# A change to a kernel

A Trainium2 kernel in raw Bass. Each change is traced through the code before it is run; then its result is given, and at the end why.

## The inputs

From the reference program:

~~~python
kernel_name = 'mk_gnn_resnorm_d4_gnn_r32_e98fc3'
~~~

The reference program's inputs, by name, type and shape:

~~~text
x: float32 [50000, 128]
src: int32 [25000]
dst: int32 [25000]
edge_weight: float32 [25000]
L0_gnn_Wm: float32 [257, 128]
L0_gnn_bm: float32 [128]
L0_gnn_W1: float32 [256, 128]
L0_gnn_b1: float32 [128]
L0_gnn_W2: float32 [128, 128]
L0_gnn_b2: float32 [128]
L1_gnn_W_src: float32 [3, 128, 128]
L1_gnn_W_dst: float32 [3, 128, 128]
L1_gnn_att: float32 [3, 128]
L1_gnn_bias: float32 [3, 128]
L2_gnn_weight: float32 [128, 256]
L2_gnn_bias: float32 [128]
L3_gnn_W1: float32 [128, 128]
L3_gnn_as1: float32 [4, 32]
L3_gnn_ad1: float32 [4, 32]
L3_gnn_b1: float32 [128]
L3_gnn_W2: float32 [128, 128]
L3_gnn_as2: float32 [4, 32]
L3_gnn_ad2: float32 [4, 32]
L3_gnn_b2: float32 [128]
L3_gnn_W3: float32 [128, 512]
L3_gnn_as3: float32 [4, 128]
L3_gnn_ad3: float32 [4, 128]
L3_gnn_b3: float32 [128]
~~~

## The kernel

This version passes the check below. Parts that the changes do not touch are left out, as marked.

~~~python
import concourse.bass as bass
from concourse import mybir
from contextlib import ExitStack
F32 = mybir.dt.float32
I32 = mybir.dt.int32
U8 = mybir.dt.uint8
BF16 = mybir.dt.bfloat16
ALU = mybir.AluOpType
ACT = mybir.ActivationFunctionType
P = 128
N, E = 50000, 25000
CH = 512
TILES = CH // P
DL, EL = 4, 5
NCH = -(-N // (CH * DL)) * DL
ECH = -(-E // (CH * EL)) * EL
NP, EP = NCH * CH, ECH * CH
DIT, EIT = NCH // DL, ECH // EL
NT = EP // P
RP = NT // 2
TAB = NP + EP
# ... lines 22 to 27 left out
CREDIT = 2 * EL
ENGINES = 5
STOP = 99
DEBUG = ()
class Stage:
    def __init__(self, sem):
        self.sem = sem
# ... lines 35 to 46 stand in the diff
        def sb(name, shape, dt=F32):
            return ctx.enter_context(nc.sbuf_tensor(name, shape, dt))
        def sem(name):
            return ctx.enter_context(nc.semaphore(name))
        def dram(name, shape, dt=F32):
            kind = "ExternalOutput" if name in dbg else "Internal"
            return nc.dram_tensor(name, shape, dt, kind=kind).ap()
        node_row = dram("node_row", [NP, 1], I32)
        table = [None] + [dram(f"table{i}", [TAB, P]) for i in range(1, 8)]
# ... lines 56 to 58 left out
        work = sb("work", [P, EP + 4 * EL * CH])
# ... lines 60 to 66 left out
        def rows(buf):
            return buf.rearrange("p (j f) -> p j f", j=TILES)
# ... lines 69 to 87 left out
        mats = {nm: sb(nm, [P, P]) for nm in
                "Wd0 Ws0 W1a W1b W2 Wz gS0 gS1 gS2 gD0 gD1 gD2 gB0 gB1 gB2 Wa Wx V1 V2 q0 q1 q2 q3 V3m".split()}
        c = {nm: sb("c_" + nm, [P, 1]) for nm in "bm b1 bz gb0 gb1 gb2 att0 att1 att2 natt0 natt1 natt2 vb1 vb2".split()}
        bc = {"gb2": sb("bc_gb2", [P, P])}
        bias3 = {nm: sb("bias_" + nm, [PARTS * 32, P], BF16) for nm in "b2 l2 b3".split()}
        ones3 = sb("ones3", [PARTS * 32, P], BF16)
        ww = sb("ww", [1, P])
        asd = {k: sb(f"asd{k}", [P, 2 * HEADS]) for k in (1, 2, 3)}
        src8 = {k: sb(f"src8{k}", [P, 2 * HEADS]) for k in (1, 2, 3)}
        dst8 = {k: sb(f"dst8{k}", [P, 2 * HEADS]) for k in (1, 2, 3)}
        block_mask = sb("block_mask", [P, HEADS])
        st = sb("st", [P, EL, TILES, 6])
        mv = sb("mv", [P, EL, TILES, 2])
        sd = sb("sd", [P, EL, TILES])
# ... lines 102 to 107 stand in the diff
        frow = sb("frow", [1, 2 * NT])
        erow = sb("erow", [1, 2 * NT + 2])
        ccol = sb("ccol", [RP, 4])
        def tmp(i):
            return work[0:RP, EP + i * 2 * P:EP + (i + 1) * 2 * P]
        T = {nm: tmp(i) for i, nm in enumerate("e s d f b t m w c u di dm".split())}
        bank = [ctx.enter_context(nc.psum_tensor(f"bank{i}", [P, CH], F32)) for i in range(8)]
        def stages(text):
            return {nm: Stage(sem(nm)) for nm in text.split()}
        all_stages = []
        def stage_set(prefix, text):
# ... lines 119 to 131 stand in the diff
        GA = stage_set("g_", "idx pre a self b la lb e row stored")
        LA = stage_set("l_", "idx gT a e row stored")
        CA = stage_set("c_", "g h t v relu r rows state")
        CM = stage_set("m_", "idx g t v c stored")
        C3 = stage_set("h_", "g h sum t v carry z")
        TL = stage_set("t_", "o y xt x r g state idx")
        s_spread = sem("spread")
# ... lines 139 to 146 left out
        def lane_sems(name, lanes):
            return [sem(f"{name}{l}") for l in range(lanes)]
        s_z = lane_sems("z_loaded", DL)
        s_zo = lane_sems("dense_store", DL)
        s_in = lane_sems("load", EL)
# ... lines 152 to 158 left out
        s_sync = sem("sync_step")
        s_zg, s_zs = sem("x_gathered"), sem("x_stored")
        s_settle, s_cz = sem("vector_step"), sem("carry_cleared")
        s_st = lane_sems("store", EL)
        block = ctx.enter_context(nc.Block())
        def at(it, lane):
# ... lines 165 to 167 left out
        def num(use, it, lane):
            return use * ECH + it * EL + lane
        def turn(use, it, per=1):
# ... lines 171 to 174 left out
        def end_phase(eng, last=False):
            phase_no[eng.engine] = phase_no.get(eng.engine, 0) + 1
            eng.drain().then_inc(s_phase, 1)
            if not last:
                eng.wait_ge(s_phase, ENGINES * phase_no[eng.engine])
                eng.nop()
        def settle(eng, s):
            eng.sem_inc(s, 1)
# ... lines 183 to 186 left out
        def rows4(src, mat, dst):
            for j in range(TILES):
                ins = nc.tensor.matmul(dst[:, j * P:(j + 1) * P], src[:, j * P:(j + 1) * P], mat[:, :],
                                       start=True, stop=True)
            return ins
        def bias_rows(nm, dst):
            four = bias3[nm][:, :].unsqueeze(1).to_broadcast([PARTS * 32, TILES, P])
            nc.tensor.matmul(dst.rearrange("p (j f) -> p j f", j=TILES), ones3[:, :], four, start=True, stop=False)
        def rows4_add(src, mat, dst, stop):
            for j in range(TILES):
                ins = nc.tensor.matmul(dst[:, j * P:(j + 1) * P], src[:, j * P:(j + 1) * P], mat[:, :],
                                       start=False, stop=stop and j == TILES - 1)
            return ins
# ... lines 200 to 230 left out
        for nm, v in (("b2", a["L0_gnn_b2"]), ("l2", a["L2_gnn_bias"]), ("b3", a["L3_gnn_b3"])):
# ... lines 232 to 241 left out
        def setup_sync(sp):
            for dst, src in col_loads:
                sp.dma_start(dst, src).then_inc(s_const, 16)
            with nc.allow_non_contiguous_dma(reason="1024 elements of the last layer's attention vectors"):
                for dst, src in loads:
                    sp.dma_start(dst, src).then_inc(s_w, 16)
            with sp.Fori(0, 5) as it:
                for l in range(2):
                    sp.wait_ge(s_mask, mask_stage.done(it * 2 + l) - 2)
# ... lines 251 to 254 left out
        def chain(eng, s):
            n = [0]
            def link(ins):
                n[0] += 1
                ins.then_inc(s, 1)
                eng.wait_ge(s, n[0])
            return link
        def setup_vector(dve):
            v = nc.vector
            link = chain(dve, s_dve)
            dve.sem_inc(s_mask, CREDIT)
            for stage in all_stages:
                dve.sem_inc(stage.sem, CREDIT)
            for l in range(EL):
                dve.sem_inc(s_st[l], 16)
            for nm in ("t0", "f0", "y0", "stored"):
                dve.sem_inc(D[nm].sem, D[nm].per_round)
# ... lines 272 to 318 left out
            link(v.tensor_tensor(mats["V3m"][:, :], mats["q0"][:, :], mats["q1"][:, :], ALU.add))
            link(v.tensor_tensor(mats["V3m"][:, :], mats["V3m"][:, :], mats["q2"][:, :], ALU.add))
            link(v.tensor_tensor(mats["V3m"][:, :], mats["V3m"][:, :], mats["q3"][:, :], ALU.add))
# ... lines 322 to 326 left out
            link(v.tensor_copy(mats["Wx"][:, :], turned[:, P:2 * P]))
            v.tensor_copy(tcol[:, 0:1], tcol[:, 1:2]).then_inc(s_set, 1)
            dve.wait_ge(s_setp, 2)
            b3 = bank[3]
# ... lines 331 to 345 left out
        def setup_tensor(pe):
# ... lines 347 to 355 left out
            b3 = bank[3]
# ... lines 357 to 371 left out
        def setup_pool(pool):
# ... lines 373 to 377 left out
            g.iota(slot_row, pattern=[[P, NT]], base=NP, channel_multiplier=1).then_inc(s_seta, 1)
            g.iota(node_iota, pattern=[[1, NP // P]], base=0, channel_multiplier=NP // P).then_inc(s_seta, 1)
# ... lines 380 to 383 left out
        def map_pool(pool):
# ... lines 385 to 417 left out
            for i, (cols, target) in enumerate(((src_col, staged), (dst_col, own[0]))):
                with pool.Fori(0, EIT) as it:
# ... lines 420 to 423 left out
                    settle(pool, s_dsc)
                    for l in range(EL):
                        for j in range(TILES):
                            pool.indirect_dma_start(rows(B[l])[:, j, :], None, a["x"],
                                                    bass.IndirectOffsetOnAxis(ap=idx[l][:, j:j + 1], axis=0))\
                                .then_inc(s_zg, 16)
                    pool.wait_ge(s_zg, it * (16 * EL * TILES) + 16 * EL * TILES * (1 + i * EIT))
                    settle(pool, s_dsc)
                    for l in range(EL):
                        pool.dma_start(slot_rows(target, at(it, l)), rows(B[l])).then_inc(s_zs, 16)
                    pool.wait_ge(s_zs, it * (16 * EL) + 16 * EL * (1 + i * EIT))
# ... lines 435 to 563 stand in the diff
                last.then_inc(LN["out"].sem, 1)
        def over_rows(vec):
# ... lines 566 to 601 stand in the diff
                for f, lag in free:
                    pool.wait_ge(f.sem, f.done(n - lag))
                    settle(pool, s_dsc)
                nc.gpsimd.tensor_copy(IDX[par][l][:, :], cols[:, bass.ds(it * (EL * TILES) + l * TILES, TILES)])\
                  .then_inc(stage.sem, 1)
                pool.wait_ge(stage.sem, stage.done(n))
                settle(pool, s_dsc)
                for j in range(TILES):
                    pool.indirect_dma_start(rows((into or GG)[par][l])[:, j, :], None, source,
# ... lines 611 to 613 left out
        def gathered(eng, phase, k, i2, par, l):
            before = sum(dmas("gathered", *p) for p in FULL_ORDER[:FULL_ORDER.index((phase, k))])
            eng.wait_ge(s_gather[par][l], i2 * (16 * TILES) + (16 * before * (EIT // 2) + 16 * TILES))
        def wait_chunk(eng, stage, n):
            eng.wait_ge(stage.sem, stage.done(n))
        def spread_mask(e0):
            return same[:, bass.ds(e0 + 1, CH)]
        def put_state(dve, src, it, l, signal):
            e0 = at(it, l)
            nc.vector.scalar_tensor_tensor(state[:, bass.ds(e0, CH)], spread_mask(e0), 0.0, src,
                                           ALU.is_equal, ALU.mult).then_inc(signal.sem, 1)
# ... lines 625 to 639 left out
        def dmas(what, phase, k):
            return {"store": {"first": 2, "scores2": 2, "scores4": 2, "combine": 1, "mean": 2},
                    "load": {"first": 1, "combine": 1, "heads": 1},
                    "load_own": {"first": 1, "combine": 2 if k == 2 else 1, "mean": 1, "heads": 2},
                    "gathered": {"scores2": TILES, "mean": TILES, "scores4": TILES}}[what].get(phase, 0)
        def landed(what, phase, k, it):
            before = sum(dmas(what, *p) for p in FULL_ORDER[:FULL_ORDER.index((phase, k))])
            per = dmas(what, phase, k)
            return it * (16 * per) + 16 * (before * EIT + per + (what == "store"))
        def rows_free(sp, phase, k, it, l):
            sp.wait_ge(s_st[l], landed("store", phase, k, it) - 16 * dmas("store", phase, k))
            settle(sp, s_sync)
        def stores_landed(sp, phase, k):
            for l in range(EL):
                sp.wait_ge(s_st[l], landed("store", phase, k, EIT - 1))
        def tail_vector(dve, k, it, into, feat, out_rows=H, res=H, par=None):
            for l in range(EL):
# ... lines 657 to 668 stand in the diff
                nc.scalar.activation(to, bank[l][:, :], ACT.Copy).then_inc(TL["x"].sem, 1)
            for l in range(EL if k in MAT_USE else 0):
                wait_chunk(act, TL["r"], num(MAT_USE[k], it, l))
                nc.scalar.activation(rows_to[l], bank[l][:, :], ACT.Copy).then_inc(TL["g"].sem, 1)
        def tail_tensor(pe, k, it, feat):
            for l in range(EL):
                wait_chunk(pe, LNS["out"], num(k, it, l))
                transpose4(H[l], bank[l]).then_inc(TL["xt"].sem, 1)
            for l in range(EL if k in MAT_USE else 0):
                wait_chunk(pe, TL["x"], num(k, it, l))
                rows4(feat[l], mats[TAILS[k]["mat"]], bank[l]).then_inc(TL["r"].sem, 1)
        def tail_sync(sp, k, it, rows_from):
            tl = TAILS[k]
            for l in range(EL):
                wait_chunk(sp, LNS["out"], num(k, it, l))
                settle(sp, s_sync)
                target, base = tl["keep"]
                sp.dma_start(slot_rows(target, at(it, l), base), rows(H[l])).then_inc(s_st[l], 16)
            for l in range(EL if k in MAT_USE else 0):
                wait_chunk(sp, TL["g"], num(MAT_USE[k], it, l))
                settle(sp, s_sync)
                sp.dma_start(slot_rows(tl["to"], at(it, l), NP), rows(rows_from[l])).then_inc(s_st[l], 16)
# ... lines 691 to 693 left out
        def first_sync(sp, use):
            with sp.Fori(0, EIT) as it:
                for l in range(EL):
                    rows_free(sp, "first", 0, it, l)
                    sp.dma_start(rows(G[l]), slot_rows(staged, at(it, l))).then_inc(s_in[l], 16)
                    sp.dma_start(rows(H[l]), slot_rows(own[0], at(it, l))).then_inc(s_in2[l], 16)
# ... lines 700 to 705 left out
        def first_tensor(pe, use):
            t = nc.tensor
            with pe.Fori(0, EIT) as it:
                for l in range(EL):
                    pe.wait_ge(s_in[l], landed("load", "first", 0, it))
                    wait_chunk(pe, TL["g"], num(0, it, l) - EL)
                    transpose4(G[l], bank[l]).then_inc(E0["gT"].sem, 1)
                for l in range(EL):
                    pe.wait_ge(s_in2[l], landed("load_own", "first", 0, it))
# ... lines 715 to 727 left out
                for l in range(EL):
                    wait_chunk(pe, E0["r"], num(0, it, l))
                    bias_rows("b2", bank[l])
                    rows4_add(A[l], mats["W2"], bank[l], True).then_inc(TL["o"].sem, 1)
                tail_tensor(pe, 0, it, A)
        def first_scalar(act, use):
            with act.Fori(0, EIT) as it:
                for l in range(EL):
                    wait_chunk(act, E0["gT"], num(0, it, l))
                    wait_chunk(act, TL["state"], num(0, it, l) - EL)
                    nc.scalar.activation(A[l], bank[l][:, :], ACT.Copy).then_inc(E0["a"].sem, 1)
# ... lines 739 to 742 left out
                for l in range(EL):
                    wait_chunk(act, E0["h"], num(0, it, l))
                    nc.scalar.activation(A[l], bank[l][:, :], ACT.Relu, bias=c["bz"][:, :]).then_inc(E0["r"].sem, 1)
# ... lines 746 to 774 left out
        def spread_done(eng, use):
            eng.wait_ge(s_spread, 2 * EIT * (use + 1))
        def scores2_sync(sp, k):
            with sp.Fori(0, EIT // 2) as i2:
                for par in range(2):
                    it = i2 * 2 + par
                    for l in range(EL):
                        gathered(sp, "scores2", k, i2, par, l)
                        settle(sp, s_sync)
                        sp.dma_start(slot_rows(staged, at(it, l)), rows(GG[par][l])).then_inc(s_st[l], 16)
                    for l in range(EL):
                        wait_chunk(sp, GA["row"], num(k, it, l))
                        settle(sp, s_sync)
                        sp.dma_start(scores[0:1, bass.ds(at(it, l), CH)], score_rows[l][0:1, :]).then_inc(s_st[l], 16)
                    for l in range(EL):
                        sp.wait_ge(s_st[l], landed("store", "scores2", k, it))
                        sp.sem_inc(GA["stored"].sem, 1)
# ... lines 792 to 819 left out
        def scores2_scalar(act, k):
            with act.Fori(0, EIT // 2) as i2:
                for par in range(2):
                    it = i2 * 2 + par
                    for l in range(EL):
                        wait_chunk(act, GA["pre"], num(k, it, l))
                        nc.scalar.activation(A[l], bank[l][:, :], ACT.Copy).then_inc(GA["a"].sem, 1)
                    for l in range(EL):
                        wait_chunk(act, GA["self"], num(k, it, l))
                        nc.scalar.activation(B[l], bank[l][:, :], ACT.Copy).then_inc(GA["b"].sem, 1)
                    for l in range(EL):
                        wait_chunk(act, GA["stored"], num(k, it, l) - EL)
                        wait_chunk(act, GA["e"], num(k, it, l))
                        nc.scalar.activation(score_rows[l][0:1, :], bank[l][0:1, :], ACT.Copy).then_inc(GA["row"].sem, 1)
        def scores2_vector(dve, k):
            spread_runs(dve, k)
            with dve.Fori(0, EIT) as it:
                for ready, buf, signal in (("a", A, "la"), ("b", B, "lb")):
                    for l in range(EL):
                        wait_chunk(dve, GA[ready], num(k, it, l))
# ... lines 840 to 855 left out
                        sp.sem_inc(LA["stored"].sem, 1)
# ... lines 857 to 1012 left out
        def split(buf, heads):
            return rows(buf) if heads == 1 else buf.rearrange("p (j f) -> p j f", j=TILES * HEADS)
# ... lines 1015 to 1066 left out
        def combine_scalar(act, k):
            with act.Fori(0, EIT) as it:
                for l in range(EL):
# ... lines 1070 to 1072 left out
                    nc.scalar.activation(B[l], A[l], ACT.Relu, bias=c[STEPS[k]["bias"]][:, :]).then_inc(CA["relu"].sem, 1)
                if k == 2:
                    tail_scalar(act, 1, it, None, None)
                else:
                    for l in range(EL):
                        wait_chunk(act, CA["r"], num(STEP_USE[k], it, l))
                        nc.scalar.activation(H[l], bank[l][:, :], ACT.Copy).then_inc(CA["rows"].sem, 1)
        def combine_tensor(pe, k):
            with pe.Fori(0, EIT) as it:
                for l in range(EL):
                    wait_chunk(pe, CA["g"], num(k, it, l))
                    wait_chunk(pe, CA["h"], num(k, it, l))
                    if k == 2:
                        wait_chunk(pe, TL["x"], num(1, it, l) - EL)
                    else:
                        wait_chunk(pe, CA["rows"], num(STEP_USE[k], it, l) - EL)
# ... lines 1089 to 1093 left out
                for l in range(EL):
                    wait_chunk(pe, CA["relu"], num(k, it, l))
                    if k == 2:
                        transpose4(B[l], bank[l]).then_inc(TL["o"].sem, 1)
                    elif STEPS[k]["mat"]:
                        rows4(B[l], mats[STEPS[k]["mat"]], bank[l]).then_inc(CA["r"].sem, 1)
# ... lines 1100 to 1105 left out
        def mean_sync(sp, k):
            with sp.Fori(0, EIT // 2) as i2:
                for par in range(2):
                    it = i2 * 2 + par
                    for l in range(EL):
                        rows_free(sp, "mean", 0, it, l)
                        sp.sem_inc(CM["stored"].sem, 1)
                        sp.dma_start(rows(H[l]), slot_rows(TAILS[2]["res"], at(it, l), TAILS[2]["base"])).then_inc(s_in2[l], 16)
# ... lines 1114 to 1120 left out
        def mean_vector(dve, k):
# ... lines 1122 to 1125 left out
            with dve.Fori(0, EIT // 2) as i2:
                for par in range(2):
# ... lines 1128 to 1132 left out
                    for l in range(EL):
                        wait_chunk(dve, CM["v"], num(0, it, l) - 1)
                        wait_chunk(dve, CM["t"], num(0, it, l))
                        v.tensor_tensor_scan(A[l], same[:, bass.ds(at(it, l), CH)], bank[l][:, :],
                                             A[(l - 1) % EL][:, CH - 1:CH], ALU.mult, ALU.add).then_inc(CM["v"].sem, 1)
                    tail_vector(dve, 2, it, GS[par], B)
        def mean_scalar(act, k):
            with act.Fori(0, EIT // 2) as i2:
                for par in range(2):
                    it = i2 * 2 + par
                    for l in range(EL):
                        wait_chunk(act, TL["r"], num(1, it, l) - EL)
                        wait_chunk(act, TL["state"], num(1, it, l) - EL)
                        nc.scalar.activation(B[l], state[:, bass.ds(at(it, l), CH)], ACT.Copy).then_inc(CM["c"].sem, 1)
                    tail_scalar(act, 2, it, B, GS[par])
        def mean_tensor(pe, k):
            with pe.Fori(0, EIT // 2) as i2:
                for par in range(2):
                    it = i2 * 2 + par
                    for l in range(EL):
                        wait_chunk(pe, CM["g"], num(0, it, l))
                        wait_chunk(pe, TL["g"], num(1, it, l) - EL)
                        transpose4(GS[par][l], bank[l]).then_inc(CM["t"].sem, 1)
                    for l in range(EL):
# ... lines 1157 to 1160 left out
                        rows4_add(B[l], mats["Wx"], bank[l], True).then_inc(TL["o"].sem, 1)
# ... lines 1162 to 1166 left out
        def heads_sync(sp, k):
            with sp.Fori(0, EIT) as it:
                for l in range(EL):
# ... lines 1170 to 1172 left out
                    wait_chunk(sp, TL["y"], num(3, it, l) - EL)
                    settle(sp, s_sync)
                    sp.dma_start(rows(G[l]), slot_rows(staged, at(it, l))).then_inc(s_in[l], 16)
                    sp.dma_start(rows(H[l]), slot_rows(table[7], at(it, l), NP)).then_inc(s_in2[l], 16)
                    sp.dma_start(rows(RES[l]), slot_rows(TAILS[3]["res"], at(it, l))).then_inc(s_in2[l], 16)
        def heads_pool(pool, k):
            first_it = 0
            def products(it, h):
                for l in range(EL):
# ... lines 1182 to 1184 left out
                    wait_chunk(pool, C3["sum"], head_num(it, h, l) - 2 * EL)
# ... lines 1186 to 1188 left out
            def scatter(it, l):
# ... lines 1190 to 1192 left out
                nc.gpsimd.tensor_copy(idx[l][:, :], last_row[:, bass.ds(it * (EL * TILES) + l * TILES, TILES)])\
                  .then_inc(TL["idx"].sem, 1)
                pool.wait_ge(TL["idx"].sem, TL["idx"].done(it * EL + l))
                settle(pool, s_dsc)
                wait_chunk(pool, LNS["out"], num(3, it, l))
# ... lines 1198 to 1217 left out
        def heads_vector(dve, k):
# ... lines 1219 to 1222 left out
            def body(it, others_before):
                for h in range(HEADS):
                    for l in range(EL):
                        n = head_num(it, h, l)
                        wait_chunk(dve, C3["g"], n)
                        wait_chunk(dve, C3["h"], n)
                        v.tensor_tensor(BH[h % 2][l], BH[h % 2][l], AH[h % 2][l], ALU.add).then_inc(C3["sum"].sem, 1)
                    for l in range(EL):
                        n = head_num(it, h, l)
                        wait_chunk(dve, C3["carry"], n - 1)
                        wait_chunk(dve, C3["z"], n - EL)
                        wait_chunk(dve, C3["t"], n)
                        v.tensor_tensor_scan(A[l], same[:, bass.ds(at(it, l), CH)], bank[l % 3][:, :],
                                             carry[:, h:h + 1], ALU.mult, ALU.add).then_inc(C3["v"].sem, 1)
                for l in range(EL):
                    wait_chunk(dve, C3["z"], head_num(it, HEADS - 1, l))
                    dve.wait_ge(s_in2[l], landed("load_own", "heads", 0, it))
                    wait_chunk(dve, LNS["out"], num(3, it, l) - EL)
                    v.tensor_tensor(SUM_ROWS[l], bank_out(3, l), RES[l], ALU.add).then_inc(TL["y"].sem, 1)
# ... lines 1242 to 1248 stand in the diff
                body(i + 1, True)
        def heads_scalar(act, k):
            with act.Fori(0, EIT) as it:
                def weigh(h):
                    for l in range(EL):
                        if h == 0:
                            act.wait_ge(s_in[l], landed("load", "heads", 0, it))
                        wait_chunk(act, C3["t"], head_num(it, h, l) - 2 * EL)
                        for j in range(TILES):
                            w = alpha[:, bass.ds(it * (EL * TILES * HEADS) + ((l * TILES + j) * HEADS + h), 1)]
                            ins = nc.scalar.activation(BH[h % 2][l][:, j * P:(j + 1) * P], G[l][:, j * P:(j + 1) * P],
                                                       ACT.Copy, scale=w)
                        ins.then_inc(C3["g"].sem, 1)
                weigh(0)
                for h in range(HEADS):
                    if h + 1 < HEADS:
                        weigh(h + 1)
                    for l in range(EL):
# ... lines 1267 to 1273 stand in the diff
                    for l in range(EL):
                        n = head_num(it, h, l)
                        wait_chunk(pe, C3["sum"], n)
                        wait_chunk(pe, C3["v"], n - 2)
                        transpose4(BH[h % 2][l], bank[l % 3]).then_inc(C3["t"].sem, 1)
                    for l in range(EL):
                        n = head_num(it, h, l)
                        wait_chunk(pe, C3["carry"], n)
                        if h == 0:
                            wait_chunk(pe, TL["y"], num(3, it, l) - EL)
                            bias_rows("b3", bank[3 + l])
                        rows4_add(A[l], mats[f"q{h}"], bank[3 + l], h == HEADS - 1).then_inc(C3["z"].sem, 1)
# ... lines 1286 to 1334 left out
        def _(pe):
# ... lines 1336 to 1339 left out
            run = dict(first=first_tensor, scores2=scores2_tensor,
                       scores4=scores4_tensor, weights=weights_tensor, combine=combine_tensor, mean=mean_tensor,
                       heads=heads_tensor)
            for i, (phase, k) in enumerate(ORDER):
                run[phase](pe, k)
                end_phase(pe, i == len(ORDER) - 1)
_WEIGHTS = ["L0_gnn_Wm", "L0_gnn_bm", "L0_gnn_W1", "L0_gnn_b1", "L0_gnn_W2", "L0_gnn_b2", "L1_gnn_W_src", "L1_gnn_W_dst",
            "L1_gnn_att", "L1_gnn_bias", "L2_gnn_weight", "L2_gnn_bias", "L3_gnn_W1", "L3_gnn_as1", "L3_gnn_ad1",
            "L3_gnn_b1", "L3_gnn_W2", "L3_gnn_as2", "L3_gnn_ad2", "L3_gnn_b2", "L3_gnn_W3", "L3_gnn_as3", "L3_gnn_ad3",
            "L3_gnn_b3"]
def kernel(**inputs):
    import numpy as _np
# ... lines 1352 to 1358 stand in the diff
    dst_all = _np.full(EP + 2, N, _np.int32)
    dst_all[0], dst_all[EP + 1] = -1, -1
    dst_all[1:E + 1] = inputs["dst"]
    ew = _np.zeros(EP, _np.float32)
    ew[:E] = inputs["edge_weight"]
    def by_tile(v):
        return _np.ascontiguousarray(v.reshape(NT, P).T)
    arrays = {"x": x, "src_col": by_tile(src), "dst_col": by_tile(dst_all[1:EP + 1]), "nxt_col": by_tile(dst_all[2:]),
              "dst_all": dst_all, "ew": ew}
    for name in _WEIGHTS:
        arrays[name] = _np.ascontiguousarray(inputs[name])
    args = {k: nc.dram_tensor("in_" + k, v.shape, mybir.dt.from_np(v.dtype), kind="ExternalInput").ap()
            for k, v in arrays.items()}
# ... lines 1372 to 1375 left out
~~~

## The check

Each version is built for the chip and then run in the instruction-level simulator with its race detector on. The run must end, and the outputs must be finite and agree with the reference within bounds. A version can fail by a data race, a semaphore race, a deadlock, NaN or inf, wrong values, a read of memory that it has not written, or a refusal by the build. The simulator fills memory that was never written with NaN and refuses most reads of bytes that still belong to an earlier tile.

## Change 1, to the kernel above

~~~diff
--- before.py
+++ after.py
@@ -35,12 +35,25 @@
     def done(self, n):
         return n + (CREDIT + 1)
 class Pass:
-    def __init__(self, sem, index, count):
-        self.sem, self.index, self.per_round = sem, index, count * DL
+    def __init__(self, sem, offsets, per_round):
+        self.sem, self.offsets, self.per_round = sem, offsets, per_round
     def done(self, it, lane):
-        return it * self.per_round + (self.per_round + self.index * DL + lane + 1)
+        return it * self.per_round + (self.per_round + self.offsets[lane])
     def done_before(self, it, lane):
-        return it * self.per_round + (self.index * DL + lane + 1)
+        return it * self.per_round + self.offsets[lane]
+EARLY, LATE = range(0, DL // 2), range(DL // 2, DL)
+GL = DL // 2
+DENSE_ORDER = [(EARLY, 1), (LATE, 4), (EARLY, 2), (LATE, 1), (EARLY, 3), (LATE, 2), (EARLY, 4), (LATE, 3)]
+def passes(sem, segments):
+    segments = [text.split() for text in segments.split("|")]
+    per_round = DL * sum(len(names) for names in segments)
+    offsets, count = {nm: {} for names in segments for nm in names}, 0
+    for lanes, segment in DENSE_ORDER:
+        for nm in segments[segment - 1]:
+            for l in lanes:
+                count += 1
+                offsets[nm][l] = count + (per_round if (lanes, segment) == (LATE, 4) else 0)
+    return {nm: Pass(sem, at, per_round) for nm, at in offsets.items()}
 def build(nc, a, out, dbg):
     ctx = ExitStack()
     with ctx:
@@ -102,6 +115,7 @@
         rs = sb("rs", [P, EL, TILES])
         carry = sb("carry", [P, HEADS])
         eps = sb("eps", [P, 1])
+        root = sb("root", [P, 1])
         score_rows = [shared[0:2 * HEADS, l * CH:(l + 1) * CH] for l in range(EL)]
         names_r = "cont contb contz contbz pre suf end".split()
         R = {nm: sb("r_" + nm, [RP, 2 * P]) for nm in names_r}
@@ -119,13 +133,10 @@
             got = {nm: Stage(sem(prefix + nm)) for nm in text.split()}
             all_stages.extend(got.values())
             return got
-        D = {}
-        for owner, text in (("tensor", "t0 m0 r0 t1 r1 t2 r2 t3 r3 t4 r4 t5 r5 t6 r6 t7 t8 r7"),
-                            ("scalar", "f0 f1 f0b xs0 f1b xs1 f0c xs2 f1c f0d p5 f1d p6 f0e x7"),
-                            ("vector", "y0 ya y1 y2 y3"), ("rows", "stored")):
-            s_pass = sem("dense_" + owner)
-            for i, nm in enumerate(text.split()):
-                D[nm] = Pass(s_pass, i, len(text.split()))
+        D = {**passes(sem("dense_tensor"), "t0 m0 r0|t1 r1 m2 r2 m3 r3|t4 r4|t5 r5 m6 r6 m7 t8 r7"),
+             **passes(sem("dense_scalar"), "f0 f1|f0b xs0 f1b xs1 f0c xs2|f1c|f0d p5 f1d p6 f0e x7"),
+             **passes(sem("dense_vector"), "y0|ya y1|y2|y3")}
+        D["stored"] = Pass(sem("dense_rows"), {l: l + 1 for l in range(DL)}, DL)
         LND = stage_set("dn_", "st var sd rs out")
         LNS = stage_set("sn_", "st var sd rs out")
         E0 = stage_set("e_", "gT a hT s m neg scan h r")
@@ -435,129 +446,170 @@
                     settle(pool, s_dsc)
         def chunk_rows(tensor, it, lane):
             return tensor[bass.ds(it * (DL * CH) + lane * CH, CH), :].rearrange("(p j) f -> p (j f)", j=TILES)
-        def norm_or_stage(eng, ready, it, l):
+        def norm_no(it, lanes, norm):
+            at = DENSE_ORDER.index((lanes, norm + 1)) + (len(DENSE_ORDER) if (lanes, norm) == (LATE, 3) else 0)
+            return it * (len(DENSE_ORDER) * GL) + at * GL
+        def norm_or_stage(eng, ready, it, lanes, l):
             if isinstance(ready, int):
-                eng.wait_ge(LND["out"].sem, LND["out"].done(it * (4 * DL) + (ready * DL + l)))
+                eng.wait_ge(LND["out"].sem, LND["out"].done(norm_no(it, lanes, ready) + l - lanes[0]))
             else:
                 eng.wait_ge(ready.sem, ready.done(it, l))
+        def dense_rounds(eng, segment, skipped):
+            for lanes, number in DENSE_ORDER:
+                if (lanes, number) == (LATE, 4):
+                    for s, n in skipped:
+                        eng.drain().then_inc(s, n)
+                else:
+                    segment(0, lanes, number)
+            with eng.Fori(0, DIT - 1) as i:
+                for lanes, number in DENSE_ORDER:
+                    segment(i if (lanes, number) == (LATE, 4) else i + 1, lanes, number)
+            segment(DIT - 1, LATE, 4)
         def dense_sync(sp):
-            def load(it):
-                for l in range(DL):
+            def load(it, lanes):
+                for l in lanes:
                     sp.dma_start(d["z"][l], chunk_rows(a["x"], it, l)).then_inc(s_z[l], 16)
-            def body(it, more):
-                if more:
-                    for l in range(DL):
+            def store(it, lanes, buf, ready, target):
+                for l in lanes:
+                    norm_or_stage(sp, ready, it, lanes, l)
+                    settle(sp, s_sync)
+                    sp.dma_start(chunk_rows(target, it, l), d[buf][l]).then_inc(s_zo[l], 16)
+            def segment(it, lanes, number):
+                if number == 1 and not isinstance(it, int):
+                    for l in lanes:
+                        sp.wait_ge(s_zo[l], it * (16 * 8))
+                        sp.sem_inc(D["stored"].sem, 1)
+                if number == 2:
+                    for l in lanes:
                         sp.wait_ge(D["y0"].sem, D["y0"].done(it, l))
                         settle(sp, s_sync)
                         sp.wait_ge(D["t0"].sem, D["t0"].done(it, l))
                         settle(sp, s_sync)
                         sp.dma_start(d["z"][l], chunk_rows(a["x"], it + 1, l)).then_inc(s_z[l], 16)
-                for buf, ready, target in (("xs0", D["xs0"], table[1]), ("xs1", D["xs1"], table[2]),
-                                           ("xs2", D["xs2"], table[3]), ("x4", 1, table[4]),
-                                           ("p5", D["p5"], table[5]), ("p6", D["p6"], table[6]),
-                                           ("x7", D["x7"], table[7]), ("xo", 3, out)):
-                    for l in range(DL):
-                        norm_or_stage(sp, ready, it, l)
-                        settle(sp, s_sync)
-                        sp.dma_start(chunk_rows(target, it, l), d[buf][l]).then_inc(s_zo[l], 16)
-                for l in range(DL):
-                    sp.wait_ge(s_zo[l], it * (16 * 8) + 16 * 8)
-                    sp.sem_inc(D["stored"].sem, 1)
-            load(0)
-            with sp.Fori(0, DIT - 1) as it:
-                body(it, True)
-            body(DIT - 1, False)
+                    store(it, lanes, "xs0", D["xs0"], table[1])
+                    store(it, lanes, "xs1", D["xs1"], table[2])
+                    store(it, lanes, "xs2", D["xs2"], table[3])
+                    store(it, lanes, "x4", 1, table[4])
+                if number == 4:
+                    store(it, lanes, "p5", D["p5"], table[5])
+                    store(it, lanes, "p6", D["p6"], table[6])
+                    store(it, lanes, "x7", D["x7"], table[7])
+                    store(it, lanes, "xo", 3, out)
+            load(0, EARLY)
+            load(0, LATE)
+            dense_rounds(sp, segment, [])
+            for l in range(DL):
+                sp.wait_ge(s_zo[l], DIT * 16 * 8)
+                sp.wait_ge(s_z[l], (DIT + 1) * 16)
         def dense_tensor(pe):
-            def t(it, buf, ready, signal, first=False):
-                for l in range(DL):
-                    n = it * DL + l
+            def second(l):
+                return bank[DL + l]
+            def t(it, lanes, buf, ready, signal, also=None, first=False):
+                for l in lanes:
                     if first:
                         pe.wait_ge(s_z[l], it * 16 + 16)
-                        pe.wait_ge(D["y3"].sem, D["y3"].done_before(it, l))
+                        pe.wait_ge(D["x7"].sem, D["x7"].done_before(it, l))
                     else:
-                        norm_or_stage(pe, ready, it, l)
+                        norm_or_stage(pe, ready, it, lanes, l)
+                    if also:
+                        pe.wait_ge(also.sem, also.done(it, l))
                     transpose4(d[buf][l], bank[l]).then_inc(D[signal].sem, 1)
-            def r(it, buf, ready, mat, signal, bias=None):
-                for l in range(DL):
+            def r(it, lanes, buf, ready, mat, signal, also=None, bias=None, to=None):
+                for l in lanes:
                     pe.wait_ge(ready.sem, ready.done(it, l))
+                    if also:
+                        pe.wait_ge(also.sem, also.done(it, l))
+                    to_bank = to(l) if to else bank[l]
                     if bias:
-                        bias_rows(bias, bank[l])
-                        rows4_add(d[buf][l], mats[mat], bank[l], True).then_inc(D[signal].sem, 1)
-                        continue
-                    rows4(d[buf][l], mats[mat], bank[l]).then_inc(D[signal].sem, 1)
-            with pe.Fori(0, DIT) as it:
-                t(it, "z", None, "t0", first=True)
-                for l in range(DL):
-                    pe.wait_ge(D["f0"].sem, D["f0"].done(it, l))
-                    nc.tensor.matmul(bank[l][:, :], mats["W1a"][:, :], d["f0"][l], start=True, stop=True)\
-                      .then_inc(D["m0"].sem, 1)
-                r(it, "f1", D["f1"], "W2", "r0", "b2")
-                t(it, "x1", 0, "t1")
-                r(it, "f0", D["f0b"], "gS0", "r1")
-                t(it, "xs0", D["xs0"], "t2")
-                r(it, "f1", D["f1b"], "gS1", "r2")
-                t(it, "xs1", D["xs1"], "t3")
-                r(it, "f0", D["f0c"], "gS2", "r3")
-                t(it, "x4", 1, "t4")
-                r(it, "f1", D["f1c"], "Wx", "r4", "l2")
-                t(it, "x5", 2, "t5")
-                r(it, "f0", D["f0d"], "V1", "r5")
-                t(it, "p5", D["p5"], "t6")
-                r(it, "f1", D["f1d"], "V2", "r6")
-                t(it, "p6", D["p6"], "t7")
-                t(it, "f0", D["f0e"], "t8")
-                r(it, "f0", D["x7"], "V3m", "r7", "b3")
+                        bias_rows(bias, to_bank)
+                        rows4_add(d[buf][l], mats[mat], to_bank, True).then_inc(D[signal].sem, 1)
+                    else:
+                        rows4(d[buf][l], mats[mat], to_bank).then_inc(D[signal].sem, 1)
+            def m(it, lanes, buf, ready, mat, signal, to=second):
+                for l in lanes:
+                    pe.wait_ge(ready.sem, ready.done(it, l))
+                    nc.tensor.matmul(to(l)[:, :], mats[mat][:, :], d[buf][l], start=True, stop=True)\
+                      .then_inc(D[signal].sem, 1)
+            def segment(it, lanes, number):
+                if number == 1:
+                    t(it, lanes, "z", None, "t0", first=True)
+                    m(it, lanes, "f0", D["f0"], "W1a", "m0", to=lambda l: bank[l])
+                    r(it, lanes, "f1", D["f1"], "W2", "r0", bias="b2")
+                if number == 2:
+                    t(it, lanes, "x1", 0, "t1")
+                    r(it, lanes, "f0", D["f0b"], "gS0", "r1")
+                    m(it, lanes, "f0", D["f0b"], "gS0", "m2")
+                    r(it, lanes, "f1", D["f1b"], "gS1", "r2", also=D["xs0"])
+                    m(it, lanes, "f1", D["f1b"], "gS1", "m3")
+                    r(it, lanes, "f0", D["f0c"], "gS2", "r3", also=D["xs1"])
+                if number == 3:
+                    t(it, lanes, "x4", 1, "t4", also=D["xs2"])
+                    r(it, lanes, "f1", D["f1c"], "Wx", "r4", bias="l2")
+                if number == 4:
+                    t(it, lanes, "x5", 2, "t5")
+                    r(it, lanes, "f0", D["f0d"], "V1", "r5")
+                    m(it, lanes, "f0", D["f0d"], "V1", "m6")
+                    r(it, lanes, "f1", D["f1d"], "V2", "r6", also=D["p5"])
+                    m(it, lanes, "f1", D["f1d"], "V2", "m7")
+                    t(it, lanes, "f0", D["f0e"], "t8", also=D["p6"])
+                    r(it, lanes, "f0", D["f0e"], "V3m", "r7", bias="b3", to=second)
+            dense_rounds(pe, segment, [(D["t0"].sem, 7 * GL)])
         def dense_scalar(act):
-            def f(it, ready, buf, signal, func=ACT.Copy, bias=None, stored=False):
-                for l in range(DL):
+            def f(it, lanes, ready, buf, signal, func=ACT.Copy, bias=None, stored=False, at=0):
+                for l in lanes:
                     act.wait_ge(ready.sem, ready.done(it, l))
                     if stored:
                         act.wait_ge(D["stored"].sem, D["stored"].done_before(it, l))
                     kw = {} if bias is None else {"bias": bias[:, :]}
-                    nc.scalar.activation(d[buf][l], bank[l][:, :], func, **kw).then_inc(D[signal].sem, 1)
-            with act.Fori(0, DIT) as it:
-                f(it, D["t0"], "f0", "f0")
-                f(it, D["m0"], "f1", "f1", ACT.Relu, c["b1"])
-                norm_scalar(act, LND, DL, it * (4 * DL))
-                f(it, D["t1"], "f0", "f0b")
-                f(it, D["r1"], "xs0", "xs0", stored=True)
-                f(it, D["t2"], "f1", "f1b", ACT.Relu, c["gb0"])
-                f(it, D["r2"], "xs1", "xs1")
-                f(it, D["t3"], "f0", "f0c", ACT.Relu, c["gb1"])
-                f(it, D["r3"], "xs2", "xs2")
-                norm_scalar(act, LND, DL, it * (4 * DL) + 1 * DL)
-                f(it, D["t4"], "f1", "f1c")
-                norm_scalar(act, LND, DL, it * (4 * DL) + 2 * DL)
-                f(it, D["t5"], "f0", "f0d")
-                f(it, D["r5"], "p5", "p5")
-                f(it, D["t6"], "f1", "f1d", ACT.Relu, c["vb1"])
-                f(it, D["r6"], "p6", "p6")
-                f(it, D["t7"], "f0", "f0e", ACT.Relu, c["vb2"])
-                f(it, D["t8"], "x7", "x7")
-                norm_scalar(act, LND, DL, it * (4 * DL) + 3 * DL)
+                    nc.scalar.activation(d[buf][l], bank[at + l][:, :], func, **kw).then_inc(D[signal].sem, 1)
+            def segment(it, lanes, number):
+                if number == 1:
+                    f(it, lanes, D["t0"], "f0", "f0")
+                    f(it, lanes, D["m0"], "f1", "f1", ACT.Relu, c["b1"])
+                if number == 2:
+                    f(it, lanes, D["t1"], "f0", "f0b")
+                    f(it, lanes, D["r1"], "xs0", "xs0", stored=True)
+                    f(it, lanes, D["m2"], "f1", "f1b", ACT.Relu, c["gb0"], at=DL)
+                    f(it, lanes, D["r2"], "xs1", "xs1")
+                    f(it, lanes, D["m3"], "f0", "f0c", ACT.Relu, c["gb1"], at=DL)
+                    f(it, lanes, D["r3"], "xs2", "xs2")
+                if number == 3:
+                    f(it, lanes, D["t4"], "f1", "f1c")
+                if number == 4:
+                    f(it, lanes, D["t5"], "f0", "f0d")
+                    f(it, lanes, D["r5"], "p5", "p5")
+                    f(it, lanes, D["m6"], "f1", "f1d", ACT.Relu, c["vb1"], at=DL)
+                    f(it, lanes, D["r6"], "p6", "p6")
+                    f(it, lanes, D["m7"], "f0", "f0e", ACT.Relu, c["vb2"], at=DL)
+                    f(it, lanes, D["t8"], "x7", "x7")
+                norm_scalar(act, LND, lanes, norm_no(it, lanes, number - 1))
+            sqrt_table()
+            dense_rounds(act, segment, [(D["f0"].sem, 6 * GL), (LND["sd"].sem, GL)])
+        def sqrt_table():
+            nc.scalar.activation(root[:, :], eps[:, :], ACT.Sqrt)
         def norm_scalar(act, LN, lanes, n0):
-            for l in range(lanes):
-                act.wait_ge(LN["var"].sem, LN["var"].done(n0 + l))
+            for l in lanes:
+                act.wait_ge(LN["var"].sem, LN["var"].done(n0 + l - lanes[0]))
                 nc.scalar.activation(sd[:, l, :], mv[:, l, :, 1], ACT.Sqrt, bias=eps[:, :])\
                   .then_inc(LN["sd"].sem, 1)
         def norm_vector(dve, LN, lanes, n0, ready, ready_sem, src, dst):
             v = nc.vector
-            for l in range(lanes):
+            for l in lanes:
                 dve.wait_ge(ready_sem, ready(l))
                 for j in range(TILES):
                     last = v.bn_stats(st[:, l, j, :], src[l][:, j * P:(j + 1) * P])
                 last.then_inc(LN["st"].sem, 1)
-            for l in range(lanes):
-                dve.wait_ge(LN["st"].sem, LN["st"].done(n0 + l))
+            for l in lanes:
+                dve.wait_ge(LN["st"].sem, LN["st"].done(n0 + l - lanes[0]))
                 settle(dve, s_settle)
                 for j in range(TILES):
                     last = v.bn_aggr(mv[:, l, j, :], st[:, l, j, :])
                 last.then_inc(LN["var"].sem, 1)
-            for l in range(lanes):
-                dve.wait_ge(LN["sd"].sem, LN["sd"].done(n0 + l))
+            for l in lanes:
+                dve.wait_ge(LN["sd"].sem, LN["sd"].done(n0 + l - lanes[0]))
                 v.reciprocal(rs[:, l, :], sd[:, l, :]).then_inc(LN["rs"].sem, 1)
-            for l in range(lanes):
-                dve.wait_ge(LN["rs"].sem, LN["rs"].done(n0 + l))
+            for l in lanes:
+                dve.wait_ge(LN["rs"].sem, LN["rs"].done(n0 + l - lanes[0]))
                 for j in range(TILES):
                     last = v.tensor_scalar(dst[l][:, j * P:(j + 1) * P], src[l][:, j * P:(j + 1) * P],
                                            mv[:, l, j, 0:1], rs[:, l, j:j + 1], ALU.subtract, ALU.mult)
@@ -566,36 +618,42 @@
             return vec[:, :].unsqueeze(1).to_broadcast([P, TILES, P])
         def dense_vector(dve):
             v = nc.vector
-            def plus(it, out_, in0, vec, ready, signal):
-                for l in range(DL):
-                    dve.wait_ge(ready.sem, ready.done(it, l))
-                    v.tensor_tensor(rows(d[out_][l]), rows(d[in0][l]), over_rows(bc[vec]), ALU.add)\
-                     .then_inc(D[signal].sem, 1)
-            def residual(it, ready, other, also, signal):
-                for l in range(DL):
+            def norm(it, lanes, number, signal, dst):
+                norm_vector(dve, LND, lanes, norm_no(it, lanes, number), lambda l: D[signal].done(it, l), D[signal].sem,
+                            d["y"], d[dst])
+            def residual(it, lanes, ready, other, also, signal, at=0):
+                for l in lanes:
                     dve.wait_ge(ready.sem, ready.done(it, l))
                     if also is None:
                         dve.wait_ge(s_z[l], it * 16 + 16)
-                        dve.wait_ge(LND["out"].sem, LND["out"].done(it * (4 * DL) + (l - DL)))
+                        dve.wait_ge(LND["out"].sem, LND["out"].done(norm_no(it, lanes, 3) - len(DENSE_ORDER) * GL + l - lanes[0]))
                     else:
-                        norm_or_stage(dve, also, it, l)
-                    v.tensor_tensor(d["y"][l], bank[l][:, :], d[other][l], ALU.add).then_inc(D[signal].sem, 1)
-            with dve.Fori(0, DIT) as it:
-                residual(it, D["r0"], "z", None, "y0")
-                norm_vector(dve, LND, DL, it * (4 * DL) + 0 * DL, lambda l: D["y0"].done(it, l), D["y0"].sem, d["y"], d["x1"])
-                plus(it, "y", "xs2", "gb2", D["xs2"], "ya")
-                for l in range(DL):
-                    dve.wait_ge(D["ya"].sem, D["ya"].done(it, l))
-                    v.scalar_tensor_tensor(d["y"][l], d["y"][l], 0.0, d["x1"][l], ALU.max, ALU.add)\
-                     .then_inc(D["y1"].sem, 1)
-                for l in range(DL):
-                    dve.wait_ge(D["stored"].sem, D["stored"].done_before(it, l))
-                    settle(dve, s_settle)
-                norm_vector(dve, LND, DL, it * (4 * DL) + 1 * DL, lambda l: D["y1"].done(it, l), D["y1"].sem, d["y"], d["x4"])
-                residual(it, D["r4"], "x4", 1, "y2")
-                norm_vector(dve, LND, DL, it * (4 * DL) + 2 * DL, lambda l: D["y2"].done(it, l), D["y2"].sem, d["y"], d["x5"])
-                residual(it, D["r7"], "x5", 2, "y3")
-                norm_vector(dve, LND, DL, it * (4 * DL) + 3 * DL, lambda l: D["y3"].done(it, l), D["y3"].sem, d["y"], d["xo"])
+                        norm_or_stage(dve, also, it, lanes, l)
+                    v.tensor_tensor(d["y"][l], bank[at + l][:, :], d[other][l], ALU.add).then_inc(D[signal].sem, 1)
+            def segment(it, lanes, number):
+                if number == 1:
+                    residual(it, lanes, D["r0"], "z", None, "y0")
+                    norm(it, lanes, 0, "y0", "x1")
+                if number == 2:
+                    for l in lanes:
+                        dve.wait_ge(D["xs2"].sem, D["xs2"].done(it, l))
+                        v.tensor_tensor(rows(d["y"][l]), rows(d["xs2"][l]), over_rows(bc["gb2"]), ALU.add)\
+                         .then_inc(D["ya"].sem, 1)
+                    for l in lanes:
+                        dve.wait_ge(D["ya"].sem, D["ya"].done(it, l))
+                        v.scalar_tensor_tensor(d["y"][l], d["y"][l], 0.0, d["x1"][l], ALU.max, ALU.add)\
+                         .then_inc(D["y1"].sem, 1)
+                    for l in lanes:
+                        dve.wait_ge(D["stored"].sem, D["stored"].done_before(it, l))
+                        settle(dve, s_settle)
+                    norm(it, lanes, 1, "y1", "x4")
+                if number == 3:
+                    residual(it, lanes, D["r4"], "x4", 1, "y2")
+                    norm(it, lanes, 2, "y2", "x5")
+                if number == 4:
+                    residual(it, lanes, D["r7"], "x5", 2, "y3", at=DL)
+                    norm(it, lanes, 3, "y3", "xo")
+            dense_rounds(dve, segment, [(D["y0"].sem, GL)] + [(LND[nm].sem, GL) for nm in ("st", "var", "rs", "out")])
         def gather4(pool, stage, cols, use, it, i2, par, source, free, into=None):
             for l in range(EL):
                 n = num(use, it, l)
@@ -657,12 +715,12 @@
                 wait_chunk(dve, TL["o"], num(k, it, l))
                 dve.wait_ge(s_in2[l], landed("load_own", *TAIL_PHASE[k], it))
                 nc.vector.tensor_tensor(into[l], bank_out(k, l), res[l], ALU.add).then_inc(TL["y"].sem, 1)
-            norm_vector(dve, LNS, EL, it * EL + k * ECH, lambda l: TL["y"].done(num(k, it, l)), TL["y"].sem, into, out_rows)
+            norm_vector(dve, LNS, range(EL), it * EL + k * ECH, lambda l: TL["y"].done(num(k, it, l)), TL["y"].sem, into, out_rows)
             for l in range(EL if k in MAT_USE else 0):
                 wait_chunk(dve, TL["x"], num(k, it, l))
                 put_state(dve, feat[l], it, l, TL["state"])
         def tail_scalar(act, k, it, feat, rows_to):
-            norm_scalar(act, LNS, EL, it * EL + k * ECH)
+            norm_scalar(act, LNS, range(EL), it * EL + k * ECH)
             for l in range(EL if k < 3 else 0):
                 wait_chunk(act, TL["xt"], num(k, it, l))
                 to = feat[l] if feat else state[:, bass.ds(at(it, l), CH)]
@@ -1242,7 +1300,7 @@
                 for l in range(EL if others_before else 0):
                     dve.wait_ge(s_out[l], it * (16 * TILES))
                     settle(dve, s_settle)
-                norm_vector(dve, LNS, EL, it * EL + 3 * ECH, lambda l: TL["y"].done(num(3, it, l)), TL["y"].sem,
+                norm_vector(dve, LNS, range(EL), it * EL + 3 * ECH, lambda l: TL["y"].done(num(3, it, l)), TL["y"].sem,
                             SUM_ROWS, OUT_ROWS)
             body(0, False)
             with dve.Fori(0, EIT - 1) as i:
@@ -1267,7 +1325,7 @@
                         wait_chunk(act, C3["v"], head_num(it, h, l))
                         nc.scalar.activation(carry[:, h:h + 1], A[l][:, CH - 1:CH], ACT.Copy)\
                           .then_inc(C3["carry"].sem, 1)
-                norm_scalar(act, LNS, EL, it * EL + 3 * ECH)
+                norm_scalar(act, LNS, range(EL), it * EL + 3 * ECH)
         def heads_tensor(pe, k):
             with pe.Fori(0, EIT) as it:
                 for h in range(HEADS):
@@ -1352,7 +1410,7 @@
     import concourse.bacc as _bacc
     from concourse.bass_utils import run_bass_kernel_spmd as _run
     nc = _bacc.Bacc("TRN2", target_bir_lowering=False, num_devices=1)
-    x = _np.zeros((NP, P), _np.float32)
+    x = _np.zeros((NP + DL * CH, P), _np.float32)
     x[:N] = inputs["x"]
     src = _np.zeros(EP, _np.int32)
     src[:E] = inputs["src"]
~~~

### Trace

1. The hunks, in order.
 - `Pass` takes an offset per lane; `DENSE_ORDER` and `passes` fix a global order of (lanes, segment).
 - New SBUF column `root` [P, 1].
 - `D` is rebuilt: the tensor list drops t2, t3, t6, t7 and gains m2, m3, m6, m7; the scalar list is unchanged; `stored` counts DL per round.
 - The dense engine programs become segments run by `dense_rounds`, skewed so that LATE segment 4 of round i runs in round i+1. Banks 4..7 are now used through `second(l)`.
 - `norm_scalar` and `norm_vector` take lane ranges; the callers pass `range(EL)`.
 - `x` gains DL*CH rows on the host.

2. Offsets. DL = 4, EARLY = 0,1, LATE = 2,3, GL = 2. For vector, segments are y0 | ya y1 | y2 | y3, so per_round = 20. The order gives E1 y0: 1,2; L4 y3: 3,4 (+20 = 23,24); E2 ya 5,6, y1 7,8; L1 y0 9,10; E3 y2 11,12; L2 ya 13,14, y1 15,16; E4 y3 17,18; L3 y2 19,20. `done` adds per_round, a credit matching `dve.sem_inc(D[nm].sem, D[nm].per_round)` for "t0", "f0", "y0", "stored". All four keys still exist. The L4 offset puts round i's late y3 in round i+1, as the program does.

3. Skipped counts in the first round. LATE 4 on tensor is t5 r5 m6 r6 m7 t8 r7: 7*GL. Scalar is f0d p5 f1d p6 f0e x7: 6*GL plus sd GL. Vector is y3: GL plus st, var, rs, out at GL each. All match. After the loop, `segment(DIT - 1, LATE, 4)` closes the last one. Each `drain().then_inc` sits on the owning engine at the position the order gives.

4. Can a drain increment be out of order with that engine's own earlier increments? A drain waits for its engine to go idle, so E1's increments land first, and later ones come after the drain.

5. `norm_no`. E1 → 0, L4 → 1 (norm 3, at 1+8), E2 → 2, L1 → 3, E3 → 4, L2 → 5, E4 → 6, L3 → 7; times 2. For LATE norm 3 of round 0: (1+8)*2 = 18, and in round 1's sequence position 1 is 16+2 = 18. It agrees. LND stages carry CREDIT = 10, `done(n)` = n+11. The skipped increments keep the count. `dense_rounds` passes `i` for LATE 4 inside the loop, where the round is i+1, so `norm_no(i, LATE, 3)` = 16i+18 = 16(i+1)+2. Consistent.
 In `residual` for y0 the wait is `norm_no(it, lanes, 3) - 16`: for EARLY it=1, 16+12-16 = 12, E4 of round 0. For LATE it=1, 16+18-16 = 18, LATE 4 of round 0, which runs in round 1 before L1. For it=0: EARLY -4 → done 7, met by credit; LATE 2 → done 13, met by the two skipped (10+2+2 = 14).

6. PE waits. `t0`, first: `x7.done_before`. x7 offsets on scalar (f0 f1 | f0b xs0 f1b xs1 f0c xs2 | f1c | f0d p5 f1d p6 f0e x7 = 15 names, per_round 60): EARLY x7 in round it-1. LATE x7's offset includes +60, so `done_before(it)` names late x7 of round it-1, run in round it. bank[l] was last read by x7 (t8); r7 goes to second(l), read by y3. Is bank l otherwise free? y0 reads bank[l] r0 in segment 1 and t1 waits norm out 0, after y0. t4 waits x4's out and xs2; r4 waits f1c; t5 waits x5's out, after y2 read bank[l]. r5 waits f0d.

7. Second bank. m2 writes second(l) after f0b. The previous reader is y3 of the earlier round (r7). Is m2 of round it ordered after it? m2 needs f0b, hence t1, hence x1's out of norm 0 in round it, which on vector's queue follows y3 of it-1 (E4 before E1; L4 before L1), and y0 waits the norm-3 out. Ordered. m3 overwrites second(l) after f1b is done (f1b read m2). m6 waits f0d, after f0c long since. m7 waits f1d, which read m6. r7 waits f0e, which read m7. r2 writes bank[l] after `also=D["xs0"]`; r3 also xs1; t4 also xs2; r6 also p5; t8 also p6. All closed.

8. Algebra. `t` transposes data; `m` is matmul(second, mats, f0) = mats.T @ f0, feature-major, the transpose of `rows4(f0, mat)`. So the transposed result equals t2 of xs0. Bias vb1, gb0 on partitions fits. `m` over 512 columns fills one bank.

9. Does f1b overwrite d["f1"] still in use? Its prior readers are r0 (E1) and now, in order, PE r0 done before y0, x1, t1. f0c writes f0 after m3 done; f0's readers r1, m2 precede m3 on PE and matmuls finish in program order. f1c writes f1 after t4, following r2 and m3. f0d after t5, following r3. f1d after m6, following r4. f0e after m7, following r5 and m6. Next f0 (round it+1) waits t0, which waits x7, hence t8; r7 also reads f0, issued after t8!

10. Is r7's read of f0 ordered before the next f0? t0 (next) is issued on PE after r7 (same lane, E4 before E1), so its completion follows r7's in program order, and f0 waits t0. Closed. Likewise f0e in flight is finished.

11. Dense sync loads. `number == 2` loads it+1 after y0 and t0 of round it; the last trip, it = DIT-1, reads row chunk DIT, hence the padded x: (NP + 2048) rows. In bounds. Waits at the end: s_z (DIT+1)*16, all loads landed. Is s_z used with a base elsewhere? map's s_zg is separate; the final count is the same lane semaphore, only dense uses printed. Does the pool's gather from `a["x"]` depend on the shape? Indices only.
 y0 and t0 are the readers of z; t0 done before y0. Two waits close it.

12. Stores. Per lane per round eight stores on s_zo: 4 in segment 2, 4 in 4. For `stored`, segment 1 with non-int it waits `it * 128` on s_zo[l]. LATE (it-1) segment 4 is issued before L1, so eight stores per round are out by then for either half. `stored.done_before(1, l)` = 5 + l; credit 4 plus increments in the order lanes 0,1 (E1), 2,3 (L1). At it=0 the credit of 4 meets 1..4. Nothing is counted that no store backs.

13. Which writes lean on `stored`? xs0 waits it on ScalarE, and xs1, xs2, p5, p6, x7 follow xs0 on that queue and in data; x4 waits on VectorE, and xo follows. The wait covers all eight stores of the lane, so each old store has landed first.

14. Could the skew make a cycle? Every engine, sync included, walks E1 L4 E2 L1 E3 L2 E4 L3. Each wait names an earlier place in that walk or an earlier stage of the same segment: t0 of E1 waits x7 of the previous E4; ScalarE's norm at the end of segment 2 waits var, which needs ya and thus xs2, issued just before. In sync, `number == 2` waits y0 and t0 of segment 1. No wait points forward. Last trip: i = 23 (DIT = 25) runs segments of round 24 and L4 of 23; then L4 of 24. All 25 rounds are covered.

15. Statistics buffers st, mv, sd, rs are indexed by lane. For one lane, a new bn_stats needs a new y. y0 waits the old norm's out directly; ya follows xs2, itself behind t1 and norm 0's out; y2 and y3 wait outs 1 and 2. mv is thus not rewritten while the older tensor_scalar reads it.

16. `sqrt_table` reads eps, already the bias of every Sqrt, and writes `root`, which no printed line reads. A one-column ACTIVATE is legal; it warms the set, since the Trainium skill on ScalarE says tables load by set. The definition of `d` and the dense call are left out, so any overlay among d buffers cannot be judged.

17. bias_rows to `second(l)` starts with start=True over all 512 columns and rows4_add accumulates with start=False in that same bank; no other group is open there. The Trainium skill on PSUM says start clears the bank's bits, and r7 is the only group in bank 4+l then.

18. Weighing: the counts, skips, bank reuse and buffer reuse all close. The riskiest new access is r7's f0 read with the next round's f0 write, closed by `act.wait_ge(ready.sem, ready.done(it, l))` on t0, whose count includes r7's increments; next is m2's write over r7's bank, closed by y0's wait on the previous norm-3 out. The forecast is a pass, with the unseen buffer layout as the residual risk.

Verdict before the run: it passes the check (chance of passing: 85 in 100).

### Result

The version deadlocked.

~~~text
DeadlockException: Deadlock detected!
simulate(): machine quiescent with 52 timeline(s) still parked — deadlock:
  core 0 I-10746: parked on SemWait { wait: SyncWait { sync_type: semaphore, id: 100, ant_name: Some("dense_tensor"), wait_mode: sem_ge_imm, wait_value: Some(1891), wait_reg: None }, receive_overhead_ns: 11 }
  core 0 I-15228: parked on SemWait { wait: SyncWait { sync_type: semaphore, id: 101, ant_name: Some("dense_scalar"), wait_mode: sem_ge_imm, wait_value: Some(1565), wait_reg: None }, receive_overhead_ns: 29 }
  core 0 I-3734: parked on SemWait { wait: SyncWait { sync_type: semaphore, id: 169, ant_name: Some("phase"), wait_mode: sem_ge_imm, wait_value: Some(10), wait_reg: None }, receive_overhead_ns: 8 }
[cut]
~~~

## Trying a fix

VectorE waits for `r7` of lane 2: LATE segment 4 of round 24 needs 24*72 + 72 + 72 + 19 = 1891 on `dense_tensor`. TensorE's `r5` waits for `f0d`, 24*60 + 60 + 60 + 5 = 1565 on `dense_scalar`. The cut message likely hides ScalarE's wait for `t5`, 1879. Each offset counts the next round's EARLY segment 1: 6, 4 and 2 increments on tensor, scalar and vector. `segment(DIT - 1, LATE, 4)` runs after the loop without that segment, so even the two `t5` reach only 72 + 25*72 + 2 = 1874. ScalarE never writes `f0d`, and all engines stall; "phase" at 10 only waits for them. The new `dense_rounds` set this off. A repair can supply these increments, and GL on every LND stage, before the closing segment. Placing them there keeps `done` and `norm_no` unchanged.

~~~diff
--- before.py
+++ after.py
@@ -455,5 +455,5 @@
             else:
                 eng.wait_ge(ready.sem, ready.done(it, l))
-        def dense_rounds(eng, segment, skipped):
+        def dense_rounds(eng, segment, skipped, absent):
             for lanes, number in DENSE_ORDER:
                 if (lanes, number) == (LATE, 4):
@@ -465,4 +465,6 @@
                 for lanes, number in DENSE_ORDER:
                     segment(i if (lanes, number) == (LATE, 4) else i + 1, lanes, number)
+            for s, n in absent:
+                eng.drain().then_inc(s, n)
             segment(DIT - 1, LATE, 4)
         def dense_sync(sp):
@@ -498,5 +500,5 @@
             load(0, EARLY)
             load(0, LATE)
-            dense_rounds(sp, segment, [])
+            dense_rounds(sp, segment, [], [])
             for l in range(DL):
                 sp.wait_ge(s_zo[l], DIT * 16 * 8)
@@ -554,5 +556,5 @@
                     t(it, lanes, "f0", D["f0e"], "t8", also=D["p6"])
                     r(it, lanes, "f0", D["f0e"], "V3m", "r7", bias="b3", to=second)
-            dense_rounds(pe, segment, [(D["t0"].sem, 7 * GL)])
+            dense_rounds(pe, segment, [(D["t0"].sem, 7 * GL)], [(D["t0"].sem, 3 * GL)])
         def dense_scalar(act):
             def f(it, lanes, ready, buf, signal, func=ACT.Copy, bias=None, stored=False, at=0):
@@ -585,5 +587,6 @@
                 norm_scalar(act, LND, lanes, norm_no(it, lanes, number - 1))
             sqrt_table()
-            dense_rounds(act, segment, [(D["f0"].sem, 6 * GL), (LND["sd"].sem, GL)])
+            dense_rounds(act, segment, [(D["f0"].sem, 6 * GL), (LND["sd"].sem, GL)],
+                         [(D["f0"].sem, 2 * GL), (LND["sd"].sem, GL)])
         def sqrt_table():
             nc.scalar.activation(root[:, :], eps[:, :], ACT.Sqrt)
@@ -654,5 +657,6 @@
                     residual(it, lanes, D["r7"], "x5", 2, "y3", at=DL)
                     norm(it, lanes, 3, "y3", "xo")
-            dense_rounds(dve, segment, [(D["y0"].sem, GL)] + [(LND[nm].sem, GL) for nm in ("st", "var", "rs", "out")])
+            vector_counts = [(D["y0"].sem, GL)] + [(LND[nm].sem, GL) for nm in ("st", "var", "rs", "out")]
+            dense_rounds(dve, segment, vector_counts, vector_counts)
         def gather4(pool, stage, cols, use, it, i2, par, source, free, into=None):
             for l in range(EL):
~~~

With the drains, `t5` reaches 1872 + 6 + 1 = 1879, `f0d` 1560 + 4 + 1 = 1565, `y3` 520 + 2 + 1 = 523, and norm 3's first out 410 + 2 + 1 = 413, each exactly what is awaited. Each drain follows its engine's earlier increments, so no wait passes early. The sync engine's closing counts already match. The remaining risk is a race in left-out buffer overlays or a fault in a later phase that the deadlock hid. Chance of passing: 85 in 100.

The patched version passed the check.

The pass confirms that the missing early increments were the fault and that the supplied totals are right; the patched version was not run on a chip. The patch cures it: each drain posts only what a segment that does not exist would have posted, and the skew stays. What it gives up is small: before the closing segment TensorE runs one more drain, ScalarE two and VectorE five, one for each entry of `absent`. The sync engine needs no such posts, since its segments signal none of these stages.

## Why change 1 failed

The rule: a target taken from a steady-state order holds on the peeled trip only if everything the order counts before it has been posted. Here the order is `DENSE_ORDER`, which sets both the offsets in `passes` and the positions in `norm_no`. Before the change each `Fori(0, DIT)` trip ran a whole round whose targets counted nothing of a later one. A chip would hang too (not run): the Trainium skill on hangs lists unsatisfiable semaphore waits as a cause.

The trace in hindsight. Step 14 went wrong. It declared "No wait points forward" and "All 25 rounds are covered", testing the order of the walk but not the counts on the last trip. Step 3 likewise said `segment(DIT - 1, LATE, 4)` "closes the last one" after counting only the first round's skipped segment.

Step 2 already held the contrary number: late y3 has offsets 23 and 24 in a 20-count round, so it presumes the next round's two early `y0` increments. After round 24 those do not exist. For lane 3 VectorE's count had to reach 24·20 + 20 + 24 = 524, against 20 + 2 + 500 = 522 available. The patched version posts the two that were missing.

Step 5 has the same gap: `norm_no` places late norm 3 after the next round's early norm, and no round follows the last one. Step 18 then summed up that "the counts, skips" close, which is false for the last late segment. The buffer and bank checks of steps 6 to 10 did not bear on this fault.

To carry over. When a loop is skewed and semaphore targets come from a steady-state order, count each semaphore at the epilogue as well as the prologue: any segment the order places before the peeled work must run, have its increments posted, or be left out of the peeled targets.
